# A change to a kernel

A Trainium2 kernel in raw Bass. Each change is traced through the code before it is run; then its result is given, and at the end why.

## The inputs

The reference program's inputs, by name, type and shape:

~~~text
L0_attn_x: float32 [16, 256, 128]
L0_attn_W_qkv: float32 [384, 128]
L0_attn_W_out: float32 [128, 128]
L0_ffn_centroids: float32 [16, 128]
L0_ffn_expert_biases: float32 [16]
L0_ffn_Wr: float32 [16, 128, 128]
L0_ffn_br: float32 [16, 128]
L0_ffn_Ws: float32 [2, 128, 128]
L0_ffn_bs: float32 [2, 128]
L1_attn_ln_gamma: float32 [128]
L1_attn_ln_beta: float32 [128]
L1_attn_w_qkv: float32 [128, 3072]
L1_attn_w_out: float32 [1024, 128]
L1_ffn_w1_w: float32 [512, 128]
L1_ffn_w1_s: float32 [512]
L1_ffn_w2_w: float32 [512, 128]
L1_ffn_w2_s: float32 [512]
L1_ffn_h1_w: float32 [512, 512]
L1_ffn_h1_s: float32 [512]
L1_ffn_h2_w: float32 [512, 512]
L1_ffn_h2_s: float32 [512]
L1_ffn_w3_w: float32 [128, 512]
L1_ffn_w3_s: float32 [128]
~~~

## The kernel

This version passes the check below. Parts that the changes do not touch are left out, as marked.

~~~python
import concourse.bass as bass
from concourse import mybir
from contextlib import ExitStack
def block_kernel(nc, x, w, const, out):
    F32 = mybir.dt.float32
    U32 = mybir.dt.uint32
    ALU = mybir.AluOpType
    ACT = mybir.ActivationFunctionType
    AX = mybir.AxisListType
    P = 128
    SEQS, LEN, E = x.shape
# ... lines 12 to 17 stand in the diff
    PAIRS = HEADS // 2
    INNER = HEADS * D
    BLK = 512
    BLOCKS = 3 * INNER // BLK
    HID_T = 512 // P
    LAYERS = 4
    LA, MOE, SA, FFN = range(LAYERS)
    ctx = ExitStack()
    with ctx:
        def sb(name, shape, dt=F32):
            return ctx.enter_context(nc.sbuf_tensor(name, shape, dt))
        def sem(name):
            return ctx.enter_context(nc.semaphore(name))
        X = sb("X", [P, SEQS * T, E])
        XnT = sb("XnT", [P, SEQS * LEN])
        U = sb("U", [P, SEQS * T, E])
        xT = sb("xT", [P, 2, LEN])
        stat = sb("stat", [P, T, 6])
        mv = sb("mv", [P, T, 2])
        ve = sb("ve", [P, T])
        rstd = sb("rstd", [P, T])
        nhalf = sb("nhalf", [P, T])
        yn = sb("yn", [P, T, E])
        xa = sb("xa", [P, T, E])
        xn = sb("xn", [P, T, E])
# ... lines 43 to 49 stand in the diff
        la_qkv = sb("la_qkv", [P, 3 * E])
        la_out = sb("la_out", [P, E])
        centT = sb("centT", [P, EXPERTS])
        ebias = sb("ebias", [P, EXPERTS])
        WrT = sb("WrT", [P, EXPERTS * E])
        br = sb("br", [EXPERTS, E])
        WsT = sb("WsT", [P, 2, E])
        Wsh = sb("Wsh", [P, E])
        bs = sb("bs", [2, E])
        gb = sb("gb", [P, 2])
        w_qkv = sb("w_qkv", [P, 3 * INNER])
        w_out = sb("w_out", [P, PAIRS, E])
# ... lines 62 to 65 left out
        w3T = sb("w3T", [P, HID_T, E])
# ... lines 67 to 69 left out
        s3 = sb("s3", [P, E])
        WORK = 2 * (2 * PAIRS * LEN + T * INNER) + 3 * 2 * LEN * 2 + 2 * PAIRS * LEN + 6 * BLK + 8 * HEADS
        work = sb("work", [P, WORK])
        top = [0]
        def carve(*shape):
            n = 1
            for s in shape:
                n *= s
            a = work[:, top[0]:top[0] + n]
            top[0] += n
            assert top[0] <= WORK
            names = "abcde"[:len(shape)]
            if len(shape) > 1:
                a = a.rearrange(f"p ({' '.join(names)}) -> p {' '.join(names)}",
                                **{c: s for c, s in zip(names, shape)})
            return a
        bank = [ctx.enter_context(nc.psum_tensor(f"bank{b}", [P, BLK], F32)) for b in range(8)]
        Y = bank[0]
        Yt = Y[:, 0:T * E].rearrange("p (t e) -> p t e", t=T)
        NT = Y[:, 256:256 + LEN]
        s_x = sem("s_x")
# ... lines 91 to 99 stand in the diff
        n_yn = [sem(f"n_yn{r}") for r in range(5)]
        n_x = [sem(f"n_x{r}") for r in range(5)]
        n_xn = [sem(f"n_xn{r}") for r in range(5)]
        n_u = [sem(f"n_u{r}") for r in range(5)]
        n_tp = [sem(f"n_tp{r}") for r in range(5)]
        n_xnT = [sem(f"n_xnT{r}") for r in range(5)]
        v_chain = [sem(f"v_chain{r}") for r in range(5)]
# ... lines 107 to 112 stand in the diff
            eng.wait_ge(held, held_value)
            eng.wait_ge(s, value)
        def i_is(i, *ns):
            return isinstance(i, int) and i in ns
        class Chain:
            def __init__(self, eng, s, per_step):
                self.eng, self.s, self.n = eng, s, per_step
            def begin(self, i):
# ... lines 121 to 142 left out
        def seq_tiles(buf, i):
            return buf[:, bass.ds(i * T, T), :] if not isinstance(i, int) else buf[:, i * T:(i + 1) * T, :]
        def tile_of(buf, i, t):
            return (buf[:, bass.ds(i * T + t, 1), :] if not isinstance(i, int)
                    else buf[:, i * T + t:i * T + t + 1, :])
        def seq_cols(buf, i):
            return buf[:, bass.ds(i * LEN, LEN)] if not isinstance(i, int) else buf[:, i * LEN:(i + 1) * LEN]
# ... lines 150 to 152 left out
        def norm_vector(dve, r, ch, y_of, y_count=1):
# ... lines 154 to 160 left out
            def post_stats(i, p):
                dve.wait_ge(y_ready[r - 1], (i + 1) * y_count)
                stats(i, 0, lambda t: y_of(p)[:, t, :])
            def post_apply(i, p):
                dve.wait_ge(n_rstd[r], i * ROUNDS[r] + 1)
                dve.wait_ge(n_x[r], reached(i))
                for t in range(T):
                    ins = nc.vector.tensor_scalar(yn[:, t, :], y_of(p)[:, t, :], mv[:, t, 0:1],
                                                  rstd[:, t:t + 1], ALU.subtract, ALU.mult)
# ... lines 170 to 180 left out
            def pre_apply(k):
                final = k == PRE[r] - 1
                def piece(i, p):
# ... lines 184 to 188 left out
                    for t in range(T):
                        src = tile_of(X, i, t).rearrange("p a e -> p (a e)") if k == 0 else xa[:, t, :]
                        ins = nc.vector.tensor_scalar((xn if final else xa)[:, t, :], src, mv[:, t, 0:1],
                                                      rstd[:, t:t + 1], ALU.subtract, ALU.mult)
# ... lines 193 to 203 left out
        def norm_pool(pool, r, i, k):
            wait_apart(pool, n_stats[r], i * ROUNDS[r] + k + 1, s_nhalf, 1)
# ... lines 206 to 215 left out
        def norm_tensor(pe, r, i):
            pe.wait_ge(n_xn[r], i + 1)
            pe.wait_ge(n_xnT[r], reached(i))
            for t in range(T):
                ins = nc.tensor.transpose(NT[:, t * P:(t + 1) * P], xn[:, t, :], ident[:, :])
            ins.then_inc(n_tp[r], 1)
        def norm_scalar(act, r, i):
            act.wait_ge(n_tp[r], i + 1)
            if r == 2:
                ins = nc.scalar.activation(seq_cols(XnT, i), NT, ACT.Identity, bias=gb[:, 1:2], scale=gb[:, 0:1])
            else:
                ins = nc.scalar.activation(seq_cols(XnT, i), NT, ACT.Copy)
            ins.then_inc(n_xnT[r], 1)
        def layer_begins(eng, l):
            eng.wait_ge(n_xnT[l], SEQS)
# ... lines 231 to 272 stand in the diff
                dve.wait_ge(a_exp, i + 1)
# ... lines 274 to 349 stand in the diff
            for t in range(T):
# ... lines 351 to 358 stand in the diff
        ixf = carve(T, 2)
        nm = carve(T)
        ez = carve(T, EXPERTS)
        zs = carve(T)
        e2 = carve(T, 2)
        rz = carve(T)
        g2 = carve(T, 2)
        oh = carve(2, T, EXPERTS)
        gates = carve(2, T, EXPERTS)
        gT = carve(2, LEN)[0:EXPERTS, :, :]
        acc = carve(2, T, E)
        ix8 = sb("ix8", [P, T, 8], U32)
        RB, SHB = bank[1], bank[2]
        XB = bank[3:7]
        b_z, b_nm, b_e, b_g, b_gt, b_gs, b_sh, b_acc = (
            sem(n) for n in ("b_z", "b_nm", "b_e", "b_g", "b_gt", "b_gs", "b_sh", "b_acc"))
        y_ready[MOE] = b_acc
        b_x = sem("b_x")
        def moe_router_tensor(pe, i, p):
            pe.wait_ge(x_ready[MOE], i + 1)
            pe.wait_ge(b_gs, reached(i))
            for t in range(T):
                ins = nc.tensor.matmul(RB[:, t * EXPERTS:(t + 1) * EXPERTS], xT[:, p, t * P:(t + 1) * P],
                                       centT[:, :], start=True, stop=True)
            ins.then_inc(b_z, 1)
        def moe_gates_tensor(pe, i, p):
            pe.wait_ge(b_g, i + 1)
            for t in range(T):
                ins = nc.tensor.transpose(RB[0:EXPERTS, 256 + t * P:256 + (t + 1) * P], gates[:, p, t, :],
                                          ident[:, :])
            ins.then_inc(b_gt, 1)
        MOE_ROUTER_MARKS = 13
        def moe_router_vector(dve, ch, i, p, part):
            if part == 0:
                dve.wait_ge(b_z, i + 1)
                bias = ebias[:, :].rearrange("p (o e) -> p o e", o=1).to_broadcast([P, T, EXPERTS])
# ... lines 395 to 401 left out
                nc.vector.tensor_scalar(nm, t8[:, :, 0], -1.0, None, ALU.mult).then_inc(b_nm, 1)
# ... lines 403 to 408 left out
            ch.mark(nc.vector.reciprocal(rz, zs))
            ch.need()
            for t in range(T):
                ch.mark(nc.vector.tensor_scalar(g2[:, t, :], e2[:, t, :], rz[:, t:t + 1], None, ALU.mult))
            ch.need()
            for t in range(T):
                for k in range(2):
                    ch.mark(nc.vector.tensor_scalar(oh[:, k, t, :], iota[:, :], ixf[:, t, k:k + 1],
                                                    g2[:, t, k:k + 1], ALU.is_equal, ALU.mult))
# ... lines 418 to 429 left out
        def moe_gates_scalar(act, i, p):
            act.wait_ge(b_gt, i + 1)
            act.wait_ge(b_sh, reached(i - 1))
            nc.scalar.activation(gT[:, p, :], RB[0:EXPERTS, 256:256 + LEN], ACT.Copy).then_inc(b_gs, 1)
        def moe_shared_tensor(pe, i, p):
            pe.wait_ge(b_gs, i + 1)
            pe.wait_ge(b_acc, reached(i * T * (EXPERTS + 1) - T * EXPERTS))
            for t in range(T):
                o = SHB[:, t * E:(t + 1) * E]
                nc.tensor.matmul(o, xT[:, p, t * P:(t + 1) * P], Wsh[:, :], start=True, stop=False)
# ... lines 440 to 442 left out
        def moe_unit_tensor(pe, i, p, u):
# ... lines 444 to 446 left out
            ins = nc.tensor.matmul(XB[u % 4][:, :], xT[:, p, t * P:(t + 1) * P], WrT[:, b * BLK:(b + 1) * BLK],
                                   start=True, stop=True)
            ins.then_inc(b_x, 1)
        def moe_start_vector(dve, i, p):
            dve.wait_ge(b_sh, i + 1)
            for t in range(T):
                nc.vector.tensor_tensor(acc[:, p, t, :], SHB[:, t * E:(t + 1) * E],
                                        tile_of(U, i, t).rearrange("p a e -> p (a e)"), ALU.add)\
                    .then_inc(b_acc, 1)
        def moe_units_vector(dve, i, p, b, half_):
            if half_ == 0:
                for t in range(T):
                    dve.wait_ge(b_x, i * UNITS_B + b * T + t + 1)
            for k in range(half_ * PER_BANK // 2, (half_ + 1) * PER_BANK // 2):
                e = b * PER_BANK + k
                for t in range(T):
                    u = b * T + t
                    dve.wait_ge(b_acc, reached(i * T * (EXPERTS + 1) + T * (e + 1) + t - 1))
                    ins = nc.vector.scalar_tensor_tensor(
                        acc[:, p, t, :], XB[u % 4][:, k * E:(k + 1) * E], gates[:, p, t, e:e + 1],
                        acc[:, p, t, :], ALU.mult, ALU.add)
# ... lines 468 to 470 left out
        top[0] = 0
        QT = carve(2, PAIRS, LEN)
        KT = carve(2, PAIRS, LEN)
        V = carve(2, T, INNER)
# ... lines 475 to 484 left out
        SB_, PB, OB, JB = bank[1:3], bank[3:5], bank[5], bank[6:8]
        c_s, c_max, c_exp, c_rec, c_pn, c_t, c_pte, c_v, c_oe = (
            sem(n) for n in ("c_s", "c_max", "c_exp", "c_rec", "c_pn", "c_t", "c_pte", "c_v", "c_oe"))
        c_junit = sem("c_junit")
        c_jv = sem("c_jv")
        c_js = sem("c_js")
        c_mul = sem("c_mul")
        c_rope = sem("c_rope")
# ... lines 493 to 499 left out
        JUNITS = len(order)
        place = {u: k for k, u in enumerate(order)}
        ROPES, TURNS = 4 * T, JUNITS - 4 * T
        def jcount(k, kinds):
            whole = sum(u[0] in kinds for u in order)
            return (k // JUNITS) * whole + sum(u[0] in kinds for u in order[:k % JUNITS])
        def sa_unit_tensor(pe, i, p, unit):
            kind, t, b = unit
            k = place[unit]
            bank_ = JB[k % 2]
            if order[(k - 2) % JUNITS][0] == "rope":
# ... lines 511 to 513 left out
            if kind == "turn":
                pe.wait_ge(c_rope, i * ROPES + 4 * t + b + 1)
                for q in range(4):
                    ins = nc.tensor.transpose(bank_[:, q * P:(q + 1) * P], rq[:, b % 2, q * P:(q + 1) * P],
                                              ident[:, :])
            else:
                if k == 0:
                    pe.wait_ge(x_ready[SA], i + 1)
                ins = nc.tensor.matmul(bank_[:, :], xT[:, p, t * P:(t + 1) * P], w_qkv[:, b * BLK:(b + 1) * BLK],
                                       start=True, stop=True)
            ins.then_inc(c_junit, 1)
        def sa_unit_vector(dve, i, p, unit):
            kind, t, b = unit
            if kind != "rope":
# ... lines 528 to 530 left out
            dve.wait_ge(c_junit, i * JUNITS + k + 1)
            dve.wait_ge(c_rope, reached(i * ROPES + ru - 1))
            src = JB[k % 2][:, :].rearrange("p (h s d) -> p h s d", s=2, d=D // 2)
            def table(m):
                return rope[:, t, b // 2, m, :].rearrange("p (o s d) -> p o s d", o=1, s=2)\
                    .to_broadcast([P, BLK // D, 2, D // 2])
            dst = [a[:, b % 2, :].rearrange("p (h s d) -> p h s d", s=2, d=D // 2) for a in (rc, rs_)]
            nc.vector.tensor_tensor(dst[0], src, table(0), ALU.mult)
            nc.vector.tensor_tensor(dst[1], src[:, :, ::-1, :], table(1), ALU.mult).then_inc(c_jv, 1)
        def sa_unit_pool(pool, i, p, unit):
            kind, t, b = unit
            if kind != "rope":
# ... lines 543 to 547 left out
            pool.wait_ge(c_junit, reached((i - back) * JUNITS + place[before] + 1))
            nc.gpsimd.tensor_tensor(rq[:, b % 2, :], rc[:, b % 2, :], rs_[:, b % 2, :], ALU.add)\
                .then_inc(c_rope, 1)
        def sa_unit_scalar(act, i, p, unit):
            kind, t, b = unit
            if kind == "rope":
                return
            k = place[unit]
            act.wait_ge(c_junit, i * JUNITS + k + 1)
            bank_ = JB[k % 2]
            if kind == "v":
                dst = V[:, p, t, (b - 4) * BLK:(b - 3) * BLK]
                src = bank_[:, :]
            else:
                dst = (QT if b < 2 else KT)[:, p, 4 * (b % 2):4 * (b % 2) + 4, t * P:(t + 1) * P]
                src = bank_[:, :].rearrange("p (q l) -> p q l", q=4)
            nc.scalar.activation(dst, src, ACT.Copy).then_inc(c_js, 1)
        def sa_scores_tensor(pe, i, p, h):
# ... lines 566 to 569 left out
            rows = slice(D * (h % 2), D * (h % 2) + D)
            for t in range(T):
                ins = nc.tensor.matmul(SB_[h % 2][:, t * LEN:(t + 1) * LEN], QT[rows, p, h // 2, t * P:(t + 1) * P],
                                       KT[rows, p, h // 2, :], start=True, stop=True)
# ... lines 574 to 589 left out
        def sa_norm_vector(dve, i, h):
            n = i * HEADS + h
            dve.wait_ge(c_exp, n + 1)
            nc.vector.reciprocal(prec[:, h, :], psum_[:, h, :]).then_inc(c_rec, 1)
            dve.wait_ge(c_rec, n + 1)
            dve.wait_ge(c_t, reached(n - 1))
            for t in range(T):
                ins = nc.vector.tensor_scalar(pn[:, h % 2, t, :], pr[:, h % 2, t, :], prec[:, h, t:t + 1], None,
                                              ALU.mult)
            ins.then_inc(c_pn, 1)
        def sa_turn_tensor(pe, i, h):
# ... lines 601 to 603 left out
            for kt in range(T):
                for t in range(T):
                    ins = nc.tensor.transpose(PB[h % 2][:, kt * LEN + t * P:kt * LEN + (t + 1) * P],
                                              pn[:, h % 2, t, kt * P:(kt + 1) * P], ident[:, :])
            ins.then_inc(c_t, 1)
        def sa_turn_scalar(act, i, h):
# ... lines 610 to 612 left out
            nc.scalar.activation(pT[:, h % 2, :, :], PB[h % 2][:, :].rearrange("p (t q) -> p t q", t=T), ACT.Copy)\
                .then_inc(c_pte, 1)
        def sa_pv_tensor(pe, i, p, h):
# ... lines 616 to 619 left out
            rows = slice(D * (h % 2), D * (h % 2) + D)
            for kt in range(T):
                ins = nc.tensor.matmul(OB[rows, 0:LEN], V[:, p, kt, h * D:(h + 1) * D], pT[:, h % 2, kt, :],
                                       start=(kt == 0), stop=(kt == T - 1))
            ins.then_inc(c_v, 1)
        def sa_pv_scalar(act, i, p, h):
            act.wait_ge(c_v, i * HEADS + h + 1)
            act.wait_ge(y_ready[SA], reached(i - 1))
            nc.scalar.activation(oTs[:, p, h // 2, :], OB[:, 0:LEN], ACT.Copy).then_inc(c_oe, 1)
        def sa_out_tensor(pe, i, p):
# ... lines 630 to 635 left out
            ins.then_inc(y_ready[SA], 1)
        NORM_LAG, TURN_LAG, PV_LAG = 1, 2, 3
# ... lines 638 to 642 left out
        def lagged(i, p, h, lag):
            if h >= lag:
                return None if i_is(i, SEQS) else (i, p, h - lag)
            return None if i_is(i, 0) else (i - 1, 1 - p, h - lag + HEADS)
        top[0] = 0
# ... lines 648 to 652 left out
        yf = carve(2, T, E)
        GB, UB = (bank[1], bank[3]), (bank[2], bank[4])
        HB = bank[5:7]
        d_g, d_u, d_tanh, d_gg, d_h, d_m1, d_a1, d_m2, d_a2, d_y = (
            sem(n) for n in ("d_g", "d_u", "d_tanh", "d_gg", "d_h", "d_m1", "d_a1", "d_m2", "d_a2", "d_y"))
        def ffn_in_tensor(pe, i, p):
            pe.wait_ge(x_ready[FFN], i + 1)
            for m in range(2):
                for banks, wT, done, empty in ((GB, w1T, d_g, d_gg), (UB, w2T, d_u, d_h)):
                    pe.wait_ge(empty, reached(2 * (i - 1) + m + 1))
                    for k in range(2):
                        ob = 2 * m + k
                        ins = nc.tensor.matmul(banks[m][:, k * LEN:(k + 1) * LEN], wT[:, ob * P:(ob + 1) * P],
                                               xT[:, p, :], start=True, stop=True)
                    ins.then_inc(done, 1)
        def ffn_in_scalar(act, i):
            for m in range(2):
                act.wait_ge(d_g, 2 * i + m + 1)
                act.wait_ge(d_gg, reached(2 * (i - 1) + m + 1))
                for k in range(2):
                    ob = 2 * m + k
                    ins = nc.scalar.activation(tg[:, m, k, :], GB[m][:, k * LEN:(k + 1) * LEN], ACT.Tanh,
                                               scale=s1h[:, ob:ob + 1])
                ins.then_inc(d_tanh, 1)
        def ffn_in_vector(dve, i, p):
            for m in range(2):
                dve.wait_ge(d_tanh, 2 * i + m + 1)
                dve.wait_ge(d_h, reached(2 * (i - 1) + m + 1))
                nc.vector.scalar_tensor_tensor(gg[:, m, :, :].rearrange("p k l -> p (k l)"),
                                               tg[:, m, :, :].rearrange("p k l -> p (k l)"), 1.0, GB[m][:, :],
                                               ALU.add, ALU.mult).then_inc(d_gg, 1)
                dve.wait_ge(d_gg, 2 * i + m + 1)
                dve.wait_ge(d_u, 2 * i + m + 1)
                if m == 0:
                    dve.wait_ge(d_m1, reached(2 * (i - 1)))
                for k in range(2):
                    ob = 2 * m + k
                    ins = nc.vector.scalar_tensor_tensor(hT[:, p, ob, :], UB[m][:, k * LEN:(k + 1) * LEN],
                                                         s12[:, ob:ob + 1], gg[:, m, k, :], ALU.mult, ALU.mult)
# ... lines 692 to 698 left out
                        ins = nc.tensor.matmul(HB[m][:, k * LEN:(k + 1) * LEN],
                                               wT[:, kb, ob * P:(ob + 1) * P], src[:, kb, :],
                                               start=(kb == 0), stop=(kb == HID_T - 1))
                ins.then_inc(written, 1)
        block = ctx.enter_context(nc.Block())
        @block.sync
        def _(sp):
# ... lines 706 to 712 stand in the diff
            sp.dma_start(la_out[:, :], w["L0_attn_W_out"]).then_inc(s_w[LA], 16)
            for c in range(1, 4):
                sp.dma_start(X[:, 8 * c:8 * c + 8, :], xv[:, 8 * c:8 * c + 8, :]).then_inc(s_x, 16)
            for dst, src in ((centT[:, :], w["L0_ffn_centroids"]), (WrT[:, :], w["L0_ffn_Wr"]),
                             (br[:, :], w["L0_ffn_br"]), (WsT[:, :, :], w["L0_ffn_Ws"]), (bs[:, :], w["L0_ffn_bs"]),
                             (ebias[:, :], w["L0_ffn_expert_biases"].to_broadcast([P, EXPERTS]))):
                sp.dma_start(dst, src).then_inc(s_w[MOE], 16)
            for dst, src in ((gb[:, 0:1], w["L1_attn_ln_gamma"]), (gb[:, 1:2], w["L1_attn_ln_beta"]),
                             (w_qkv[:, :], w["L1_attn_w_qkv"]),
                             (w_out[:, :, :], w["L1_attn_w_out"].rearrange("(q p) e -> p q e", p=P))):
                sp.dma_start(dst, src).then_inc(s_w[SA], 16)
            for dst, src in ((w1T[:, :], w["L1_ffn_w1_w"]), (w2T[:, :], w["L1_ffn_w2_w"]),
# ... lines 725 to 728 left out
                             (s3[:, :], w["L1_ffn_w3_s"].to_broadcast([P, E]))):
                sp.dma_start(dst, src).then_inc(s_w[FFN], 16)
# ... lines 731 to 735 left out
        def _(pool):
            nc.gpsimd.memset(nhalf[:, :], -0.5).then_inc(s_nhalf, 1)
            pool.wait_ge(s_nhalf, 1)
            over_all(pool, lambda i: norm_pool(pool, 0, i, 0))
            pool.wait_ge(n_xnT[0], SEQS)
            pool_xT(pool, LA, 0, 0)
            pool_xT(pool, LA, 1, 1)
            def la_step(i, p):
                if not i_is(i, 0, 1):
                    norm_pool(pool, 1, i - LA_LAG, 0)
                if not i_is(i, SEQS - 2, SEQS - 1):
                    pool_xT(pool, LA, i + 2, p)
                if not i_is(i, 0, 1):
                    norm_pool(pool, 1, i - LA_LAG, 1)
            over_sequences(pool, la_step, 4)
            for i in range(SEQS - LA_LAG, SEQS):
# ... lines 752 to 768 left out
            def sa_step(i, p):
                more = not (i_is(i, SEQS - 1))
                if more:
                    pool_xT(pool, SA, i + 1, 1 - p)
                for h in range(HEADS):
                    if more:
                        for u in slots[h]:
                            sa_unit_pool(pool, i + 1, 1 - p, u)
                    if h in SA_ROUND_SLOTS and not (i_is(i, 0)):
                        norm_pool(pool, 3, i - 1, SA_ROUND_SLOTS.index(h))
# ... lines 779 to 791 left out
        def _(dve):
            chains = [Chain(dve, v_chain[r], n) for r, n in enumerate(
                (norm_marks(0), norm_marks(1), norm_marks(2), norm_marks(3), norm_marks(4)))]
            def run_piece(r, pieces, k, i, p):
                ch = chains[r]
                if k == 0:
                    ch.begin(i)
# ... lines 799 to 830 stand in the diff
                run_piece(1, n1, k, SEQS - 1, 1)
            layer_begins(dve, MOE)
            dve.wait_ge(s_w[MOE], 16 * 6)
            nc.vector.tensor_tensor(Wsh[:, :], WsT[:, 0, :], WsT[:, 1, :], ALU.add).then_inc(s_wsh, 1)
            dve.wait_ge(s_wsh, 1)
            nc.vector.tensor_scalar(Wsh[:, :], Wsh[:, :], 0.5, None, ALU.mult).then_inc(s_wsh, 1)
            rch = Chain(dve, b_rch, MOE_ROUTER_MARKS)
            rch.begin(0)
            for part in range(2):
                moe_router_vector(dve, rch, 0, 0, part)
            rch.end()
            n2 = norm_vector(dve, 2, chains[2], lambda p: acc[:, p, :, :], T * (EXPERTS + 1))
            def moe_step(i, p):
                moe_start_vector(dve, i, p)
                for slot, (what, part) in enumerate(MOE_SLOTS):
                    moe_units_vector(dve, i, p, slot // 2, slot % 2)
                    if what == "norm" and not i_is(i, 0):
                        run_piece(2, n2, part, i - 1, 1 - p)
                    if what == "router" and not i_is(i, SEQS - 1):
                        if part == 0:
                            rch.begin(i + 1)
                        moe_router_vector(dve, rch, i + 1, 1 - p, part)
            over_sequences(dve, moe_step)
            for k in range(len(n2)):
                run_piece(2, n2, k, SEQS - 1, 1)
# ... lines 856 to 859 left out
            def sa_slot(i, p, h):
                at = lagged(i, p, h, NORM_LAG)
                if at:
                    sa_norm_vector(dve, at[0], at[2])
                if not i_is(i, SEQS):
                    sa_max_vector(dve, i, h)
            def sa_step(i, p):
                for h in range(HEADS):
# ... lines 868 to 871 left out
                    if h in SA_PIECE_SLOTS and not i_is(i, 0):
                        run_piece(3, n3, SA_PIECE_SLOTS.index(h), i - 1, 1 - p)
# ... lines 874 to 876 left out
            for k in range(len(n3)):
                run_piece(3, n3, k, SEQS - 1, 1)
            layer_begins(dve, FFN)
            dve.wait_ge(s_w[FFN], 16 * 7)
            nc.vector.tensor_scalar(s1h[:, :], fs[:, 0, :], 0.5, None, ALU.mult).then_inc(s_fs, 1)
            dve.wait_ge(s_fs, 1)
            nc.vector.tensor_tensor(s12[:, :], s1h[:, :], fs[:, 1, :], ALU.mult).then_inc(s_fs, 1)
            dve.wait_ge(s_fs, 2)
            ffn_in_vector(dve, 0, 0)
            n4 = norm_vector(dve, 4, chains[4], lambda p: yf[:, p, :, :])
            def ffn_step(i, p):
                if not (i_is(i, 0)):
                    for k in range(len(n4)):
                        run_piece(4, n4, k, i - 1, 1 - p)
# ... lines 891 to 893 left out
                nc.vector.tensor_tensor(
                    yf[:, p, :, :], Yt,
                    s3[:, :].rearrange("p (o e) -> p o e", o=1).to_broadcast([P, T, E]), ALU.mult)\
                    .then_inc(y_ready[FFN], 1)
            over_sequences(dve, ffn_step)
            for k in range(len(n4)):
                run_piece(4, n4, k, SEQS - 1, 1)
# ... lines 901 to 918 stand in the diff
            la_step(SEQS, 0)
            norm_scalar(act, 1, SEQS - 1)
            layer_begins(act, MOE)
            act.wait_ge(s_w[SA], 16 * 4)
            moe_router_scalar(act, 0, 0)
            moe_gates_scalar(act, 0, 0)
            def moe_step(i, p):
# ... lines 926 to 937 left out
            def sa_slot(i, p, h):
                if not i_is(i, SEQS):
                    sa_exp_scalar(act, i, h)
                at = lagged(i, p, h, TURN_LAG)
                if at:
                    sa_turn_scalar(act, at[0], at[2])
# ... lines 944 to 946 left out
                at = lagged(i, p, h, PV_LAG)
                if at and at[2] % 2 == 1:
                    sa_pv_scalar(act, *at)
# ... lines 950 to 959 left out
            act.wait_ge(s_fs, 2)
            ffn_in_scalar(act, 0)
            def gelu(i, product, dst, written, done):
                for m in range(2):
                    act.wait_ge(written, 2 * i + m + 1)
                    for k in range(2):
                        ob = 2 * m + k
                        ins = nc.scalar.activation(dst[:, ob, :], HB[m][:, k * LEN:(k + 1) * LEN], ACT.Gelu,
                                                   scale=fs[:, 2 + product, ob:ob + 1])
                    ins.then_inc(done, 1)
            def ffn_step(i, p):
                act.wait_ge(d_m2, reached(2 * i))
                gelu(i, 0, f1, d_m1, d_a1)
                if not (i_is(i, SEQS - 1)):
                    ffn_in_scalar(act, i + 1)
                act.wait_ge(d_y, reached(i))
                gelu(i, 1, f2, d_m2, d_a2)
# ... lines 977 to 999 stand in the diff
                    la_out_tensor(pe, i - 1)
            over_sequences(pe, la_step, 4)
            la_step(SEQS, 0)
            norm_tensor(pe, 1, SEQS - 1)
            layer_begins(pe, MOE)
            pe.wait_ge(s_w[MOE], 16 * 6)
            pe.wait_ge(s_wsh, 2)
# ... lines 1007 to 1009 left out
            def moe_step(i, p):
                more = not i_is(i, SEQS - 1)
                for u in range(UNITS_B):
                    moe_unit_tensor(pe, i, p, u)
                    if u == 3 and more:
# ... lines 1015 to 1017 left out
                if more:
# ... lines 1019 to 1027 left out
            def sa_slot(i, p, h):
                if not i_is(i, SEQS):
                    sa_scores_tensor(pe, i, p, h)
                at = lagged(i, p, h, TURN_LAG)
                if at:
                    sa_turn_tensor(pe, at[0], at[2])
# ... lines 1034 to 1036 left out
                at = lagged(i, p, h, PV_LAG)
                if at:
                    sa_pv_tensor(pe, *at)
# ... lines 1040 to 1053 left out
            def ffn_step(i, p):
# ... lines 1055 to 1061 left out
                pe.wait_ge(y_ready[FFN], reached(i))
# ... lines 1063 to 1084 left out
    "L1_ffn_h2_w": lambda a: a.T,
    "L1_ffn_w3_w": lambda a: a.T,
    "L1_ffn_w3_s": lambda a: a[None, :],
}
def _constants(np):
    f = np.float32
    p = np.arange(128)
    c = {"ident": np.eye(128, dtype=f)}
# ... lines 1093 to 1100 stand in the diff
    pos = np.maximum(np.arange(256) - 1, 0).astype(f)
    ang = pos[:, None] * inv[None, :].astype(f)
    cos = np.concatenate([np.cos(ang), np.cos(ang)], -1)
    sin = np.concatenate([-np.sin(ang), np.sin(ang)], -1)
    cs = np.stack([cos, sin], 1).astype(f)
    both = np.stack([cs * f(64 ** -0.5), cs], 1)
    c["rope"] = both.reshape(2, 128, 2, 2, 64).transpose(1, 0, 2, 3, 4)
    return c
def kernel(**inputs):
    import numpy as np
# ... lines 1111 to 1115 left out
    def given(name, a):
        a = np.ascontiguousarray(a)
        arrays[f"in_{name}"] = a
        return nc.dram_tensor(f"in_{name}", a.shape, mb.dt.from_np(a.dtype), kind="ExternalInput").ap()
    x = given("x", np.asarray(inputs["L0_attn_x"]))
    w = {n: given(n, lay(np.asarray(inputs[n]))) for n, lay in _WEIGHTS.items()}
    scales = np.stack([np.asarray(inputs[f"L1_ffn_{n}_s"]).reshape(4, 128) for n in ("w1", "w2", "h1", "h2")])
    w["L1_ffn_scales"] = given("L1_ffn_scales", scales.transpose(2, 0, 1))
    const = {n: given(n, a) for n, a in _constants(np).items()}
    shape = inputs["L0_attn_x"].shape
    out = nc.dram_tensor("out_0", shape, mb.dt.float32, kind="ExternalOutput").ap()
# ... lines 1127 to 1129 left out
~~~

## The check

Each version is built for the chip and then run in the instruction-level simulator with its race detector on. The run must end, and the outputs must be finite and agree with the reference within bounds. A version can fail by a data race, a semaphore race, a deadlock, NaN or inf, wrong values, a read of memory that it has not written, or a refusal by the build. The simulator fills memory that was never written with NaN and refuses most reads of bytes that still belong to an earlier tile.

## Change 1, to the kernel above

~~~diff
--- before.py
+++ after.py
@@ -12,6 +12,7 @@
     T = LEN // P
     EPS = 1e-5
     LA_GROUPS, LA_PER_GROUP, LA_D = 4, 4, 8
+    LA_HEADS = LA_GROUPS * LA_PER_GROUP
     EXPERTS, PER_BANK = 16, 4
     UNITS_B = T * EXPERTS // PER_BANK
     HEADS, D = 16, 64
@@ -43,7 +44,8 @@
         ident = sb("ident", [P, P])
         tri = sb("tri", [P, P])
         hm = sb("hm", [P, LA_PER_GROUP])
-        om = sb("om", [P, LA_PER_GROUP, 32])
+        gm = sb("gm", [P, LA_GROUPS])
+        sm = sb("sm", [P, LA_HEADS, LA_D + 1])
         iota = sb("iota", [P, EXPERTS])
         half = sb("half", [2, P])
         rope = sb("rope", [P, T, 2, 2, D])
@@ -91,9 +93,9 @@
         s_const = sem("s_const")
         s_w = [sem(f"s_w{l}") for l in range(LAYERS)]
         s_out = sem("s_out")
-        s_nhalf, s_vm, s_wsh, s_fs, b_rch = (sem(n) for n in ("s_nhalf", "s_vm", "s_wsh", "s_fs", "b_rch"))
+        s_nhalf, s_va, s_wsh, s_fs, b_rch = (sem(n) for n in ("s_nhalf", "s_va", "s_wsh", "s_fs", "b_rch"))
         x_ready = [sem(f"x_ready{l}") for l in range(LAYERS)]
-        a_proj = sem("a_proj")
+        a_qk, a_v = sem("a_qk"), sem("a_v")
         y_ready = [sem(f"y_ready{l}") for l in range(LAYERS)]
         n_stats = [sem(f"n_stats{r}") for r in range(5)]
         n_rstd = [sem(f"n_rstd{r}") for r in range(5)]
@@ -107,6 +109,8 @@
         p_chain = [sem(f"p_chain{r}") for r in range(5)]
         def reached(count):
             return max(count, 0) if isinstance(count, int) else count
+        def at_most_all(count):
+            return min(count, SEQS) if isinstance(count, int) else count
         def wait_apart(eng, s, value, held, held_value):
             if not isinstance(value, int):
                 eng.lower_val(value)
@@ -231,42 +235,55 @@
             if l == 1:
                 eng.wait_ge(n_u[1], SEQS)
         def pool_xT(pool, l, i, p):
-            last_use, per_seq = ((a_proj, 1), (b_x, UNITS_B), (c_junit, JUNITS), (d_u, 2))[l]
+            last_use, per_seq = ((a_v, 1), (b_x, UNITS_B), (c_junit, JUNITS), (d_u, 2))[l]
             pool.wait_ge(last_use, reached(per_seq * (i - 1)))
             nc.gpsimd.tensor_copy(xT[:, p, :], seq_cols(XnT, i)).then_inc(x_ready[l], 1)
         top[0] = 0
+        VA = LA_D + 1
         neg = carve(BLK)
         ex = carve(BLK)
         qk = carve(2, BLK)
         qblk = carve(2, LA_PER_GROUP, LEN)
-        vm = carve(2, T, LA_GROUPS, LA_PER_GROUP, 32)
-        vm_all = work[:, top[0] - 2 * T * LA_GROUPS * LA_PER_GROUP * 32:top[0]]
-        at0 = carve(2, LA_PER_GROUP, LEN)
-        at1 = carve(2, LA_PER_GROUP, P)
-        den = carve(LEN)
-        rden = carve(LEN)
+        kblk = carve(2, LA_GROUPS, LEN)
+        va = carve(2, T, LA_HEADS * VA)
+        va_all = work[:, top[0] - 2 * T * LA_HEADS * VA:top[0]]
+        at = carve(4, LA_PER_GROUP, P)
+        ktok = carve(P)
+        state = carve(LA_HEADS * VA)
+        den = carve(T * LA_HEADS)
+        rden = carve(T * LA_HEADS)
+        o = carve(T, E)
         oT = carve(LEN)
-        QKB, VB = bank[1], bank[2]
-        ND = bank[3:5]
-        SC = bank[5:8]
-        a_neg, a_exp, a_feat, a_qb, a_vm = (sem(n) for n in ("a_neg", "a_exp", "a_feat", "a_qb", "a_vm"))
-        a_s = [sem(f"a_s{k}") for k in range(3)]
-        a_m = [sem(f"a_m{k}") for k in range(3)]
-        a_nd, a_den, a_rden, a_oT = (sem(n) for n in ("a_nd", "a_den", "a_rden", "a_oT"))
+        QKB, TB, NB = bank[1], bank[2], bank[3]
+        KTB = TB[:, 256:256 + P]
+        STB = TB[:, 256:256 + LA_HEADS * VA]
+        SC = bank[4:8]
+        N = NB[:, 0:T * LA_HEADS * VA]
+        NH = N.rearrange("p (h c) -> p h c", c=VA)
+        a_neg, a_exp, a_feat, a_qb, a_kb, a_va = (
+            sem(n) for n in ("a_neg", "a_exp", "a_feat", "a_qb", "a_kb", "a_va"))
+        a_s, a_m = sem("a_s"), sem("a_m")
+        a_kt, a_ktok, a_sg, a_state = (sem(n) for n in ("a_kt", "a_ktok", "a_sg", "a_state"))
+        a_nd, a_den, a_rden, a_o, a_ot, a_oT = (
+            sem(n) for n in ("a_nd", "a_den", "a_rden", "a_o", "a_ot", "a_oT"))
         G4 = LA_GROUPS
-        def la_proj_tensor(pe, i, p):
+        UNITS_A = 2 * LA_GROUPS
+        def la_qk_tensor(pe, i, p):
             pe.wait_ge(x_ready[LA], i + 1)
             pe.wait_ge(a_feat, reached(i))
-            pe.wait_ge(a_vm, reached(i))
             nc.tensor.matmul(QKB[:, 0:LEN], la_qkv[:, 0:E], xT[:, p, :], start=True, stop=True)
-            nc.tensor.matmul(QKB[:, LEN:2 * LEN], la_qkv[:, E:2 * E], xT[:, p, :], start=True, stop=True)
-            for t in range(T):
-                ins = nc.tensor.matmul(VB[:, t * E:(t + 1) * E], xT[:, p, t * P:(t + 1) * P],
+            nc.tensor.matmul(QKB[:, LEN:2 * LEN], la_qkv[:, E:2 * E], xT[:, p, :], start=True, stop=True)\
+                .then_inc(a_qk, 1)
+        def la_v_tensor(pe, i, p):
+            pe.wait_ge(x_ready[LA], i + 1)
+            pe.wait_ge(a_state, reached(i))
+            for t in range(T):
+                ins = nc.tensor.matmul(TB[:, t * E:(t + 1) * E], xT[:, p, t * P:(t + 1) * P],
                                        la_qkv[:, 2 * E:3 * E], start=True, stop=True)
-            ins.then_inc(a_proj, 1)
+            ins.then_inc(a_v, 1)
         def la_feat_vector(dve, i, p, part):
             if part == 0:
-                dve.wait_ge(a_proj, i + 1)
+                dve.wait_ge(a_qk, i + 1)
                 dve.wait_ge(a_exp, reached(i))
                 nc.vector.tensor_scalar(neg, QKB[:, :], 0.0, None, ALU.min).then_inc(a_neg, 1)
             else:
@@ -274,76 +291,96 @@
                 dve.wait_ge(a_nd, reached(G4 * (i - 1)))
                 nc.vector.scalar_tensor_tensor(qk[:, p, :], QKB[:, :], 0.0, ex, ALU.max, ALU.add)\
                     .then_inc(a_feat, 1)
-        def la_feat_scalar(act, i, p):
+        def la_exp_scalar(act, i):
             act.wait_ge(a_neg, i + 1)
             act.wait_ge(a_feat, reached(i))
             nc.scalar.activation(ex, neg, ACT.Exp).then_inc(a_exp, 1)
-            act.wait_ge(a_proj, i + 1)
+        def la_v_scalar(act, i, p):
+            act.wait_ge(a_v, i + 1)
             act.wait_ge(a_nd, reached(G4 * (i - 1)))
-            for j in range(LA_PER_GROUP):
-                c = slice(j * LA_D, (j + 1) * LA_D)
-                ins = nc.scalar.activation(
-                    vm[:, p, :, :, j, c].rearrange("p t g c -> p (t g) c"),
-                    VB[:, 0:T * E].rearrange("p (a c) -> p a c", c=32)[:, :, c], ACT.Copy)
-            ins.then_inc(a_vm, 1)
-        def la_qblk_scalar(act, i, p):
+            nc.scalar.activation(va[:, p, :, :].rearrange("p t (h c) -> p (t h) c", c=VA)[:, :, 0:LA_D],
+                                 TB[:, 0:T * E].rearrange("p (a c) -> p a c", c=LA_D), ACT.Copy)\
+                .then_inc(a_va, 1)
+        def la_blocks_scalar(act, i, p):
             act.wait_ge(a_feat, i + 1)
             act.wait_ge(a_nd, reached(G4 * (i - 1)))
             for j in range(LA_PER_GROUP):
                 ins = nc.scalar.activation(qblk[:, p, j, :], qk[:, p, 0:LEN], ACT.Copy, scale=hm[:, j:j + 1])
             ins.then_inc(a_qb, 1)
-        def la_scores_tensor(pe, i, p, g):
-            n = i * G4 + g
-            rows = slice(32 * g, 32 * g + 32)
-            for kind, (kt, qt) in enumerate(((0, 0), (0, 1), (1, 1))):
-                pe.wait_ge(a_m[kind], reached(n))
-                nc.tensor.matmul(SC[kind][:, :], qk[rows, p, LEN + kt * P:LEN + (kt + 1) * P],
-                                 qblk[rows, p, :, qt * P:(qt + 1) * P], start=True, stop=True)\
-                    .then_inc(a_s[kind], 1)
+            for g in range(LA_GROUPS):
+                nc.scalar.activation(kblk[:, p, g, :], qk[:, p, LEN:2 * LEN], ACT.Copy, scale=gm[:, g:g + 1])\
+                    .then_inc(a_kb, 1)
+        def la_scores_tensor(pe, i, p, g, t):
+            u = 2 * g + t
+            if u == 0:
+                pe.wait_ge(a_qb, i + 1)
+            if t == 0:
+                pe.wait_ge(a_kb, G4 * i + g + 1)
+            pe.wait_ge(a_m, reached(UNITS_A * i + u - 3))
+            nc.tensor.matmul(SC[u % 4][:, :], kblk[:, p, g, t * P:(t + 1) * P],
+                             qblk[:, p, :, t * P:(t + 1) * P], start=True, stop=True).then_inc(a_s, 1)
+        def la_mask_vector(dve, i, g, t):
+            u = 2 * g + t
+            tri4 = tri[:, :].rearrange("p (o l) -> p o l", o=1).to_broadcast([P, LA_PER_GROUP, P])
+            dve.wait_ge(a_s, UNITS_A * i + u + 1)
+            dve.wait_ge(a_nd, reached(G4 * i + g - 1))
+            nc.vector.tensor_tensor(at[:, u % 4, :, :], SC[u % 4][:, :].rearrange("p (j l) -> p j l", j=LA_PER_GROUP),
+                                    tri4, ALU.mult).then_inc(a_m, 1)
+        def la_ktok_tensor(pe, i, p):
+            pe.wait_ge(a_va, i + 1)
+            pe.wait_ge(a_oT, reached(i - 1))
+            pe.wait_ge(a_feat, i + 1)
+            nc.tensor.transpose(KTB, qk[:, p, LEN:LEN + P], ident[:, :]).then_inc(a_kt, 1)
+        def la_ktok_scalar(act, i):
+            act.wait_ge(a_kt, i + 1)
+            act.wait_ge(a_sg, reached(i))
+            nc.scalar.activation(ktok, KTB, ACT.Copy).then_inc(a_ktok, 1)
+        def la_state_tensor(pe, i, p):
+            pe.wait_ge(a_ktok, i + 1)
+            nc.tensor.matmul(STB, ktok, va[:, p, 0, :], start=True, stop=True).then_inc(a_sg, 1)
+        def la_state_vector(dve, i):
+            dve.wait_ge(a_sg, i + 1)
+            dve.wait_ge(a_nd, reached(G4 * i))
+            nc.vector.tensor_tensor(state, STB, sm[:, :, :].rearrange("p h c -> p (h c)"), ALU.mult)\
+                .then_inc(a_state, 1)
         def la_sums_tensor(pe, i, p, g):
-            n = i * G4 + g
             if g == 0:
-                pe.wait_ge(a_oT, reached(i - 1))
-                pe.wait_ge(a_vm, i + 1)
-            for kind in range(3):
-                pe.wait_ge(a_m[kind], n + 1)
-            rows = slice(32 * g, 32 * g + 32)
-            s = g % 2
-            for first, of in ((0, lambda t, j: vm[:, p, t, g, j, :]), (LEN, lambda t, j: om[:, j, :])):
+                pe.wait_ge(a_o, reached(i))
+                pe.wait_ge(a_va, i + 1)
+            if g == 0:
+                pe.wait_ge(a_state, i + 1)
+                nc.tensor.matmul(N[:, LA_HEADS * VA:2 * LA_HEADS * VA], qk[:, p, P:2 * P], state,
+                                 start=True, stop=False)
+            pe.wait_ge(a_m, UNITS_A * i + 2 * g + 2)
+            for t in range(T):
                 for j in range(LA_PER_GROUP):
-                    nc.tensor.matmul(ND[p][rows, first:first + LEN], of(0, j), at0[:, s, j, :], start=(j == 0),
-                                     stop=False)
-                for j in range(LA_PER_GROUP):
-                    ins = nc.tensor.matmul(ND[p][rows, first + P:first + LEN], of(1, j), at1[:, s, j, :],
-                                           start=False, stop=(j == LA_PER_GROUP - 1))
+                    h = LA_PER_GROUP * g + j
+                    ins = nc.tensor.matmul(NH[:, t * LA_HEADS + h, :], at[:, (2 * g + t) % 4, j, :],
+                                           va[:, p, t, h * VA:(h + 1) * VA], start=False,
+                                           stop=(t == T - 1 and h == LA_HEADS - 1))
             ins.then_inc(a_nd, 1)
-        def la_mask_vector(dve, i, g, kind):
-            n = i * G4 + g
-            s = g % 2
-            tri4 = tri[:, :].rearrange("p (o l) -> p o l", o=1).to_broadcast([P, LA_PER_GROUP, P])
-            dst = at0[:, s, :, 0:P] if kind == 0 else at1[:, s, :, :]
-            dve.wait_ge(a_s[kind], n + 1)
-            dve.wait_ge(a_nd, reached(n - 1))
-            nc.vector.tensor_tensor(dst, SC[kind][:, :].rearrange("p (j l) -> p j l", j=LA_PER_GROUP),
-                                    tri4, ALU.mult).then_inc(a_m[kind], 1)
-        def la_copy_scalar(act, i, g):
-            n = i * G4 + g
-            act.wait_ge(a_nd, reached(n - 1))
-            act.wait_ge(a_s[1], n + 1)
-            nc.scalar.activation(at0[:, g % 2, :, P:2 * P],
-                                 SC[1][:, :].rearrange("p (j l) -> p j l", j=LA_PER_GROUP), ACT.Copy)\
-                .then_inc(a_m[1], 1)
-        def la_divide_vector(dve, i, p, part):
-            if part == 0:
-                dve.wait_ge(a_nd, G4 * (i + 1))
-                nc.vector.tensor_scalar(den, ND[p][:, LEN:2 * LEN], 1e-6, None, ALU.max).then_inc(a_den, 1)
-                dve.wait_ge(a_den, i + 1)
-                dve.wait_ge(a_oT, reached(i))
-                nc.vector.reciprocal(rden, den).then_inc(a_rden, 1)
-            else:
-                dve.wait_ge(a_rden, i + 1)
-                dve.wait_ge(y_ready[LA], reached(i))
-                nc.vector.tensor_tensor(oT, ND[p][:, 0:LEN], rden, ALU.mult).then_inc(a_oT, 1)
+        def la_divide_vector(dve, i):
+            dve.wait_ge(a_nd, G4 * (i + 1))
+            nc.vector.tensor_scalar(den, NH[:, :, LA_D], 1e-6, None, ALU.max).then_inc(a_den, 1)
+            dve.wait_ge(a_den, i + 1)
+            nc.vector.reciprocal(rden, den).then_inc(a_rden, 1)
+            dve.wait_ge(a_rden, i + 1)
+            dve.wait_ge(a_ot, reached(i))
+            nc.vector.tensor_tensor(
+                o.rearrange("p t (h c) -> p (t h) c", c=LA_D), NH[:, :, 0:LA_D],
+                rden.rearrange("p (h c) -> p h c", c=1).to_broadcast([P, T * LA_HEADS, LA_D]), ALU.mult)\
+                .then_inc(a_o, 1)
+        def la_turn_tensor(pe, i):
+            pe.wait_ge(a_o, i + 1)
+            pe.wait_ge(a_state, at_most_all(i + 2))
+            pe.wait_ge(a_va, at_most_all(i + 3))
+            for t in range(T):
+                ins = nc.tensor.transpose(TB[:, t * P:(t + 1) * P], o[:, t, :], ident[:, :])
+            ins.then_inc(a_ot, 1)
+        def la_turn_scalar(act, i):
+            act.wait_ge(a_ot, i + 1)
+            act.wait_ge(y_ready[LA], reached(i))
+            nc.scalar.activation(oT, TB[:, 0:LEN], ACT.Copy).then_inc(a_oT, 1)
         def la_out_tensor(pe, i):
             pe.wait_ge(a_oT, i + 1)
             pe.wait_ge(n_xnT[1], reached(i))
@@ -351,8 +388,6 @@
                 ins = nc.tensor.matmul(Yt[:, t, :], oT[:, t * P:(t + 1) * P], la_out[:, :], start=True, stop=True)
             ins.then_inc(y_ready[LA], 1)
         LA_LAG = 2
-        LA_PROJ_SLOT, LA_FEAT_SLOTS, LA_QBLK_SLOT = 0, (1, 2), 3
-        LA_DIVIDE_SLOTS, LA_OUT_SLOT = (1, 2), 3
         top[0] = 0
         zr = carve(T, EXPERTS)
         t8 = carve(T, 8)
@@ -706,7 +741,7 @@
             xv = x.rearrange("b (t p) e -> p (b t) e", p=P)
             ov = out.rearrange("b (t p) e -> p (b t) e", p=P)
             sp.dma_start(X[:, 0:8, :], xv[:, 0:8, :]).then_inc(s_x, 16)
-            for name, dst in (("ident", ident), ("tri", tri), ("hm", hm), ("om", om), ("iota", iota),
+            for name, dst in (("ident", ident), ("tri", tri), ("hm", hm), ("gm", gm), ("sm", sm), ("iota", iota),
                               ("half", half), ("rope", rope)):
                 sp.dma_start(dst[:], const[name]).then_inc(s_const, 16)
             sp.dma_start(la_qkv[:, :], w["L0_attn_W_qkv"]).then_inc(s_w[LA], 16)
@@ -799,32 +834,31 @@
                 pieces[k](i, p)
                 if k == len(pieces) - 1:
                     ch.end()
-            nc.vector.memset(vm_all, 0.0).then_inc(s_vm, 1)
+            nc.vector.memset(va_all, 1.0).then_inc(s_va, 1)
             pieces = norm_vector(dve, 0, chains[0], None)
             dve.wait_ge(s_x, 64)
             over_all(dve, lambda i: [run_piece(0, pieces, k, i, 0) for k in range(len(pieces))])
-            dve.wait_ge(s_const, 16 * 7)
+            dve.wait_ge(s_const, 16 * 8)
             for part in range(2):
                 la_feat_vector(dve, 0, 0, part)
             n1 = norm_vector(dve, 1, chains[1], lambda p: Yt)
-            def la_slot(i, p, g):
-                more, behind, lag = (not i_is(i, SEQS - 1, SEQS), not i_is(i, 0), not i_is(i, 0, 1))
-                live = not i_is(i, SEQS)
-                if live:
-                    la_mask_vector(dve, i, g, 0)
-                if lag:
-                    run_piece(1, n1, g, i - LA_LAG, p)
-                if behind and g in LA_DIVIDE_SLOTS:
-                    la_divide_vector(dve, i - 1, 1 - p, LA_DIVIDE_SLOTS.index(g))
-                if more and g == LA_FEAT_SLOTS[0]:
-                    la_feat_vector(dve, i + 1, 1 - p, 0)
-                if live:
-                    la_mask_vector(dve, i, g, 2)
-                if more and g == LA_FEAT_SLOTS[1]:
-                    la_feat_vector(dve, i + 1, 1 - p, 1)
             def la_step(i, p):
+                more, live = not i_is(i, SEQS - 1, SEQS), not i_is(i, SEQS)
                 for g in range(LA_GROUPS):
-                    la_slot(i, p, g)
+                    if g == 1 and not i_is(i, 0):
+                        la_divide_vector(dve, i - 1)
+                    if live:
+                        la_mask_vector(dve, i, g, 0)
+                    if g == 0 and live:
+                        la_state_vector(dve, i)
+                    if g == 1 and more:
+                        la_feat_vector(dve, i + 1, 1 - p, 0)
+                    if not i_is(i, 0, 1):
+                        run_piece(1, n1, g, i - LA_LAG, p)
+                    if live:
+                        la_mask_vector(dve, i, g, 1)
+                    if g == 2 and more:
+                        la_feat_vector(dve, i + 1, 1 - p, 1)
             over_sequences(dve, la_step, 4)
             la_step(SEQS, 0)
             for k in range(len(n1)):
@@ -901,18 +935,21 @@
         @block.scalar
         def _(act):
             over_all(act, lambda i: norm_scalar(act, 0, i))
-            act.wait_ge(s_vm, 1)
-            la_feat_scalar(act, 0, 0)
-            la_qblk_scalar(act, 0, 0)
+            act.wait_ge(s_va, 1)
+            la_exp_scalar(act, 0)
+            la_v_scalar(act, 0, 0)
+            la_blocks_scalar(act, 0, 0)
+            la_ktok_scalar(act, 0)
             def la_step(i, p):
-                more, live = not i_is(i, SEQS - 1, SEQS), not i_is(i, SEQS)
-                for g in range(LA_GROUPS):
-                    if more and g == LA_QBLK_SLOT:
-                        la_qblk_scalar(act, i + 1, 1 - p)
-                    if live:
-                        la_copy_scalar(act, i, g)
-                    if more and g == LA_FEAT_SLOTS[0]:
-                        la_feat_scalar(act, i + 1, 1 - p)
+                more = not i_is(i, SEQS - 1, SEQS)
+                if more:
+                    la_exp_scalar(act, i + 1)
+                    la_v_scalar(act, i + 1, 1 - p)
+                if not i_is(i, 0):
+                    la_turn_scalar(act, i - 1)
+                if more:
+                    la_blocks_scalar(act, i + 1, 1 - p)
+                    la_ktok_scalar(act, i + 1)
                 if not i_is(i, 0, 1):
                     norm_scalar(act, 1, i - LA_LAG)
             over_sequences(act, la_step, 4)
@@ -977,23 +1014,32 @@
             over_sequences(act, ffn_step)
         @block.tensor
         def _(pe):
-            pe.wait_ge(s_const, 16 * 7)
+            pe.wait_ge(s_const, 16 * 8)
             over_all(pe, lambda i: norm_tensor(pe, 0, i))
             pe.wait_ge(s_w[LA], 32)
-            la_proj_tensor(pe, 0, 0)
+            la_qk_tensor(pe, 0, 0)
+            la_v_tensor(pe, 0, 0)
+            la_ktok_tensor(pe, 0, 0)
             def la_step(i, p):
                 more, live = not i_is(i, SEQS - 1, SEQS), not i_is(i, SEQS)
-                if live:
-                    pe.wait_ge(a_qb, i + 1)
                 for g in range(LA_GROUPS):
                     if live:
-                        la_scores_tensor(pe, i, p, g)
+                        for t in range(T):
+                            la_scores_tensor(pe, i, p, g, t)
+                    if g == 0 and live:
+                        la_state_tensor(pe, i, p)
+                    if g == 2 and not i_is(i, 0):
+                        la_turn_tensor(pe, i - 1)
                     if g >= 1 and live:
                         la_sums_tensor(pe, i, p, g - 1)
                     if g == 0 and not i_is(i, 0):
                         la_sums_tensor(pe, i - 1, 1 - p, LA_GROUPS - 1)
-                    if more and g == LA_PROJ_SLOT:
-                        la_proj_tensor(pe, i + 1, 1 - p)
+                    if g == 0 and more:
+                        la_qk_tensor(pe, i + 1, 1 - p)
+                    if g == 1 and more:
+                        la_v_tensor(pe, i + 1, 1 - p)
+                    if g == 3 and more:
+                        la_ktok_tensor(pe, i + 1, 1 - p)
                 if not i_is(i, 0, 1):
                     norm_tensor(pe, 1, i - LA_LAG)
                 if not i_is(i, 0):
@@ -1093,8 +1139,9 @@
     c["tri"] = (p[:, None] <= p[None, :]).astype(f)
     j = np.arange(4)
     c["hm"] = ((p[:, None] % 32) // 8 == j[None, :]).astype(f) * f(8 ** -0.5)
-    col = np.arange(32)
-    c["om"] = np.broadcast_to((col[None, :] // 8 == j[:, None]).astype(f)[None], (128, 4, 32))
+    c["gm"] = (p[:, None] // 32 == j[None, :]).astype(f)
+    own = (p[:, None] // 8 == np.arange(16)[None, :]).astype(f) * f(8 ** -0.5)
+    c["sm"] = np.broadcast_to(own[:, :, None], (128, 16, 9))
     c["iota"] = np.broadcast_to(np.arange(16, dtype=f)[None], (128, 16))
     c["half"] = np.full((2, 128), 0.5, f)
     inv = f(1.0) / np.power(f(10000.0), np.arange(0, 64, 2, dtype=f) / f(64))
~~~

### Trace

1. Hunks in diff order.
- `LA_HEADS` = 16. `om` goes; `gm` [P,4] and `sm` [P,16,9] come. `s_vm` becomes `s_va`, and `a_proj` splits into `a_qk`, `a_v`. `at_most_all` is new.
- `pool_xT` for LA now follows `a_v`.
- LA carving: `kblk`, `va`, `at`, `ktok`, `state`, `o`. Banks: 1 QKB, 2 TB (V, K transpose, state, turn), 3 NB, 4 to 7 SC. New semaphores `a_kb`, `a_va`, `a_kt`, `a_ktok`, `a_sg`, `a_state`, `a_o`, `a_ot`.
- LA helpers rewritten: tile 1 reaches tile 0 through a K-V state, output is token-major, then transposed.
- Constant DMAs become 8. The vector, scalar and tensor schedules change, and so do the host constants.

2. Space. Carves: 512+512+1024+2048+2048+576+2048+128+144+32+32+256+256 = 9616 elements. WORK = 12288+3072+4096+3072+128 = 22656. Outside it, growth is 148−128 = 20 floats, or 80 bytes. N spans 288 columns and STB ends at column 400, both inside 512.

3. Constants. The list ident, tri, hm, gm, sm, iota, half, rope has eight entries, so `16 * 8` is exact on DVE and PE. ScalarE has no printed own wait before reading `hm` and `gm`. `act.wait_ge(a_feat, i + 1)` follows DVE's feature op, issued after `s_const`, and closes it. Shapes (128,4) and (128,16,9) match the tiles.

4. Ones column. `va_all` is the last 2·2·144 = 576 elements at that point, exactly `va`. ScalarE writes columns 0:8 of each nine after `s_va`; column 8 stays 1.0. PE reads after `a_va`, so both writers precede it.

5. Mathematics. `kblk` keeps rows of group g, `qblk` keeps (p%32)//8 == j scaled by 8^-0.5, so the product is head 4g+j. SC is [key, j, query] and `tri` keeps key ≤ query. `at` as the stationary operand with `va` [key, 9] gives [query, 9] at `NH[:, t*16+h]`. For tile 1 the state is ktok^T·va = [feature, 144], masked by `sm` (p//8 == h, same scale), against `qk[:, p, P:2*P]`, the queries of tile 1. V channel 8h+c matches the feature order. Numerator and denominator have the same scale in both paths, as formerly.

6. Does the accumulation in NB work with one `start=True`? The state matmul writes columns 144:288 with it. The Trainium skill's PSUM page says the bits of the whole 2 KiB bank are cleared for the quadrants written, and data stays. Columns 144:288 then have bits set, so tile 1's products add. Columns 0:144 are clear, so each tile-0 head, written once, overwrites. Nothing else is open in the bank, and the bits of each column are consistent over all 128 partitions. Stale values cannot enter.

7. Is NB overwritten while read? `sums(i,0)` waits `a_o >= i`, so the divide of i−1 has ended. The divide waits `a_nd >= 4(i+1)`. Within the divide, `rden` is rewritten before the `a_ot` wait; does the previous multiply still read it? `a_nd` of sequence i came after `sums(i,0)`, which waited for `a_o >= i`. That orders it.

8. SC and `at` rings. Scores for unit u wait `a_m >= 8i+u-3`, that is, unit u−4 masked. The mask waits `a_nd >= 4i+g-1`, so sums through group g−2 are finished, and these used units 2g−4 and 2g−3. First trip: u=0 gives max(−3,0)=0. i=5, u=6: 43, unit index 42 masked. Both sides hold.

9. TB is the crowded bank. Writes in PE order for middle step i=5:
- `state(5)`, columns 256:400, after `a_ktok >= 6`: ScalarE has read KTB.
- `v(6)`, columns 0:256, after `a_state >= 6`: DVE has read STB.
- `turn(4)`, after `a_o >= 5`, `a_state >= 6`, `a_va >= 7`: ScalarE has read V of 6.
- `ktok(6)`, after `a_va >= 7`, `a_oT >= 5`, `a_feat >= 7`: the turn has been read.
Readers never meet each other: ScalarE's V read follows `v(6)`, hence the state read, and DVE's next state read follows `ktok(6)`. So each write to the bank follows the last read.

10. Ends. Prologue: `ktok(0)` waits `a_va >= 1`, `a_feat >= 1`, both from sequence 0 work. Step SEQS: `turn(SEQS-1)` asks `a_state` min(SEQS+1,SEQS) and `a_va` min(SEQS+2,SEQS), both reached. In a symbolic trip `at_most_all` does not clamp; the call asks for i+2 V copies. The `i_is(i, SEQS - 1, SEQS)` test needs an integer at SEQS−1, so symbolic i is at most SEQS−2 and asks at most SEQS. The body of `over_sequences` is left out.

11. Deadlock, step i across engines.
- PE g0: u0,u1, `state(i)`, `sums(i-1,3)`, `qk(i+1)`. `state(i)` needs `ktok` copied on ScalarE at the end of step i−1, which needs PE's transpose at g3 of i−1: earlier.
- DVE g0: mask u0 needs `a_nd >= 4i-1`, done at g3 of i−1. `state_vector(i)` needs `a_nd >= 4i`, from `sums(i-1,3)`, which needs only masks of i−1.
- PE g1: `sums(i,0)` needs `a_o >= i`, `a_state`, masks u0,u1; DVE divides i−1 right after g0. Then `v(i+1)`.
- PE g2: `turn(i-1)` needs `a_va >= i+2`: ScalarE does `exp(i+1)` after DVE's part 0 in g1, then V. DVE's g2 mask needs `a_nd >= 4i+1`, from PE g1. DVE's g3 mask needs `a_nd >= 4i+2`, from `sums(i,1)`, after the turn, whose needs are all met by g1.
- PE g3: `ktok(i+1)` needs DVE's part 1 at g2, and `a_oT >= i`, from ScalarE's turn, which needs `y_ready >= i-1`, given at the end of step i−1.
- ScalarE then does the blocks, which wait for DVE's part 1, and after them ktok and norm in the same order as PE supplies them. No cycle.

12. Buffer reuse. `qk`, `va`, `qblk`, `kblk` slots for i+1 are written after `a_nd >= 4i`, so every sum of i−1 is over, and its scores and state before it; the tensor engine page says matmuls complete in program order. `ktok` waits `a_sg`, `state` waits `a_nd >= 4i`, `o` waits `a_ot`, `oT` waits `y_ready[LA]`. `neg` waits `a_exp`, `ex` waits `a_feat`. QKB's next write waits `a_feat`. `xT` reuse follows `a_v`, issued after the same sequence's qk matmuls.

13. Semaphores. `a_m` and `a_s` now each have one incrementing engine; `a_kb` rises four per sequence from ScalarE alone and is awaited as 4i+g+1. No wait mixes incrementers.

14. Legality. The state product has one PSUM input (STB) with `sm` in SBUF; the divide has NH with `rden`. ScalarE and VectorE write these to SBUF. GpSimd touches no PSUM. Matmul outputs are fp32 within one bank. Leaving the LA layer, the last `y_ready` and `n_xnT[1]` imply all LA reads finished before banks and `work` are reused. Whether left-out top-level lines rebind short names such as `o` or `at` cannot be seen; the printed later uses are local.

15. Weighing. No fault found. The riskiest access is PE's traffic into TB against ScalarE's and DVE's reads; `pe.wait_ge(a_state, at_most_all(i + 2))` with `pe.wait_ge(a_va, at_most_all(i + 3))` closes the turn, and `a_va` with `a_oT` closes the K transpose. Second is the single bank-wide start in NB, carried by the written bits. The forecast is a pass.

Verdict before the run: it passes the check (chance of passing: 87 in 100).

### Result

The version passed the check.

## Why change 1 passed

A near version failed with a data race:

~~~text
PsumBankConflict: PSUM bank conflict (core 0): Activation READ(bank2) and the earlier PE WRITE(bank2) both use PSUM bank 2, partitions 0-31, and nothing orders them: the earlier instruction is PE instruction #106 and engine Activation is only synchronized with PE instructions through #102.
Prior Instruction I-6073 :  PE Matmult out=[dt.float32@bank2_set+128:[[512, 128], [1, 128]]] in=[dt.float32@ident_set:[[128, 128], [1, 128]], dt.float32@work_set+9232:[[22656, 128], [1, 128]]] start_tensor_calc=True stop_tensor_calc=True is_transpose=True tile_size=(128, 128) tile_position=(0, 0)  update:S[a_ot]++1
[cut]
~~~

From that version to this one:

~~~diff
--- before.py
+++ after.py
@@ -110,4 +110,6 @@
         def reached(count):
             return max(count, 0) if isinstance(count, int) else count
+        def at_most_all(count):
+            return min(count, SEQS) if isinstance(count, int) else count
         def wait_apart(eng, s, value, held, held_value):
             if not isinstance(value, int):
@@ -371,7 +373,6 @@
         def la_turn_tensor(pe, i):
             pe.wait_ge(a_o, i + 1)
-            following = min(i + 2, SEQS) if isinstance(i, int) else i + 2
-            pe.wait_ge(a_state, following)
-            pe.wait_ge(a_va, following)
+            pe.wait_ge(a_state, at_most_all(i + 2))
+            pe.wait_ge(a_va, at_most_all(i + 3))
             for t in range(T):
                 ins = nc.tensor.transpose(TB[:, t * P:(t + 1) * P], o[:, t, :], ident[:, :])
~~~

The weak place is bank 2 (`TB`), which PE writes four ways and ScalarE and DVE read. In step i, PE issues `la_v_tensor(pe, i + 1, 1 - p)` at g 1 and `la_turn_tensor(pe, i - 1)` at g 2. Both write columns 0:256, and ScalarE copies V of i+1 between them. With argument i-1, `pe.wait_ge(a_va, at_most_all(i + 3))` asks for i+2 copies, which includes V of i+1. PE can therefore start the turn only after that read.

The near version asked for only i+1 copies through `following`, so V of i+1 could still be unread. Its message names the transpose of `o`: the input offset 9232 is 9104 + 128, so t = 1, writing `bank2_set+128`. It conflicts with an Activation read ordered only through PE #102. The reader's instruction is cut off, but a count of the PE products, with 16 sequences (32 tiles of X, T = 2), fits the V copy in `la_v_scalar`: in step 1 the last matmul of `la_v_tensor(pe, 2, ...)` is #102, the two scores at g 2 are #103 and #104, and the turn is #105 and #106.

The rule is in the message and on the Trainium skill's PSUM page: two engines on one bank and quadrant need an order. Here the overwrite would also destroy V.

`at_most_all` keeps the larger count reachable: turn SEQS-1 would ask for SEQS+2 copies and only SEQS exist. The `a_ktok`, `a_state`, `a_oT` and `a_va` waits close the other writes to `TB`. In the kernel before the change V had bank 2 to itself as `VB`. Chip behaviour was not run.

The trace in hindsight. The forecast was right. Step 9 decided it: for step 5 it lists `v(6)` before `turn(4)` and gives the turn `a_va >= 7`, exactly the count the near version lowered to 6. Step 10 recounts the end: SEQS+1 and SEQS+2 both clamp to SEQS. The carve total 9616 recounts, and the message's 9232 agrees with `o` beginning at 9104. Step 10 leaned on the left-out body of `over_sequences`, and step 14 on left-out top-level names; the pass settles both for the simulator, along with the no-cycle finding of step 11.

To carry over. When a change puts several products into one PSUM bank, list the writing engine's order in a middle step, with the reads of the other engines, and check that each write waits for any read of the bank that comes between it and the write just before it, counting the call's own argument (here i-1). Then check that the count is still reachable in the last step.
